# A change to a kernel

A Trainium2 kernel in raw Bass. Each change is traced through the code before it is run; then its result is given, and at the end why.

## The inputs

From the reference program:

~~~python
kernel_name = 'mk_conv_preact_d4_conv_nhwc128_r4_915453'
~~~

The reference program's inputs, by name, type and shape:

~~~text
x: float32 [16, 28, 28, 32]
L0_conv_w_qkv: float32 [32, 96]
L0_conv_b_qkv: float32 [96]
L0_conv_w_proj: float32 [32, 32]
L0_conv_b_proj: float32 [32]
L1_conv_w1: float32 [4, 8, 8]
L1_conv_dw: float32 [3, 3, 1, 32]
L1_conv_in_proj_w: float32 [64, 32]
L1_conv_conv1d_w: float32 [32, 3]
L1_conv_conv1d_b: float32 [32]
L1_conv_x_proj_w: float32 [24, 32]
L1_conv_dt_proj_w: float32 [32, 8]
L1_conv_dt_proj_b: float32 [32]
L1_conv_A_log: float32 [32, 8]
L1_conv_D_param: float32 [32]
L1_conv_out_proj_w: float32 [32, 32]
L1_conv_gamma: float32 [32]
L1_conv_beta: float32 [32]
L1_conv_w2: float32 [4, 8, 8]
L1_conv_wout: float32 [4, 8, 8]
L2_conv_Wa1: float32 [32, 16]
L2_conv_ba1: float32 [16]
L2_conv_Wa2: float32 [32, 16]
L2_conv_ba2: float32 [16]
L2_conv_Wb1: float32 [32, 16]
L2_conv_bb1: float32 [16]
L2_conv_Wb2: float32 [32, 16]
L2_conv_bb2: float32 [16]
L2_conv_ln2_g: float32 [16]
L2_conv_ln2_b: float32 [16]
L2_conv_Wg: float32 [32, 32]
L2_conv_bg: float32 [32]
L2_conv_Wz: float32 [16, 32]
L2_conv_bz: float32 [32]
L3_conv_Wix: float32 [32, 32]
L3_conv_Wim: float32 [32, 32]
L3_conv_Wfx: float32 [32, 32]
L3_conv_Wfm: float32 [32, 32]
L3_conv_Wcx: float32 [32, 32]
L3_conv_Wcm: float32 [32, 32]
L3_conv_Wox: float32 [32, 32]
L3_conv_Wom: float32 [32, 32]
L3_conv_bi: float32 [1, 32]
L3_conv_bf: float32 [1, 32]
L3_conv_bc: float32 [1, 32]
L3_conv_bo: float32 [1, 32]
~~~

## The kernel

This version passes the check below. Parts that the changes do not touch are left out, as marked.

~~~python
import numpy as np
import concourse.bass as bass
from concourse import mybir
from contextlib import ExitStack
F32 = mybir.dt.float32
BF16 = mybir.dt.bfloat16
ALU = mybir.AluOpType
ACT = mybir.ActivationFunctionType
AX = mybir.AxisListType
P = 128
B, H, W, C = 16, 28, 28, 32
G = P // C
J = B // G
T = H * W
N = J * T
SP = 7
LP = T // SP
# ... lines 18 to 23 stand in the diff
NS = N // ST
R, DS = 8, 8
C2 = 16
HT = T // 2
EPS = 1e-5
LN_EXP = "natural_log_exp_and_others"
LN_FINE = "natural_log"
SCALE = HD ** -0.5
(U_Q, U_K, U_V, U_P, U_A, U_B, U_G, U_X, U_M) = (0, 1, 2, 3, 4, 5, 6, 7, 11)
(U_Z, U_X2, U_WO, U_OUT, U_U, U_DL, U_CV, NU) = (15, 16, 17, 18, 19, 22, 23, 32)
def build(nc, a, out):
    ctx = ExitStack()
    with ctx:
        def sb(name, shape, stack=ctx, dtype=F32):
            return stack.enter_context(nc.sbuf_tensor(name, shape, dtype))
        def sem(name):
            return ctx.enter_context(nc.semaphore(name))
        X = sb("X", [P, N])
        XN = sb("XN", [P, N])
        XP = sb("XP", [P, 2, 30 * 30])
        SX = sb("SX", [P, G, 30 * 30])
        W3 = sb("W3", [3 * C, 3, C])
        BD = sb("BD", [P, U_CV, P])
        WBC = sb("WBC", [P, P])
        sel = sb("sel", [3 * C, DS, P], ctx, BF16)
        ident = sb("ident", [P, P])
        bd = sb("bd", [P, G])
        m16 = sb("m16", [P, 16])
        mask8 = sb("mask8", [P, NH])
        m8 = sb("m8", [P, 8])
        maskz = sb("maskz", [P, G])
        WZ = sb("WZ", [P, 8, C])
        VB = sb("VB", [P, P])
        BL = sb("BL", [3 * C, G, C])
        pick = sb("pick", [3 * C, 4, 112], ctx, BF16)
        BAB = sb("BAB", [P, 2, C])
        epsc = sb("epsc", [P, 1])
        early_ln = sb("early_ln", [P, 1])
        ones = sb("ones", [P, 2, C])
        negone = sb("negone", [P, 1])
        vec = sb("vec", [P, 16])
        (V_BQ, V_BK, V_BV, V_BP, V_CB, V_DTB, V_D, V_GA, V_BE, V_BG, V_BZ, V_LG, V_BQS, V_BZF, V_BO) = range(15)
        lnb = sb("lnb", [C2, 1])
        nmr = sb("nmr", [P, J])
        Aneg = sb("Aneg", [P, DS])
        W4 = sb("W4", [P, NU, C])
        wzraw = sb("wzraw", [P, C])
# ... lines 71 to 76 left out
        banks = [pairs[i // 2][:, i % 2, :] for i in range(8)]
# ... lines 78 to 90 left out
        xw = sb("xw", [P, 2, NW, WP], att)
        Qw = sb("Qw", [P, 2, NW, WP], att)
        Ks = sb("Ks", [P, 2, NW, WT], att)
        Km = sb("Km", [P, 2, NW, NH, WT], att)
        Vst = sb("Vst", [P, 2, 2, NW // 2, G, 2, C], att)
        Ts = sb("Ts", [P, G, 8, WT], att)
        Pr = sb("Pr", [P, 2, G, 8, WP], att)
        PT = sb("PT", [P, G, 2, 2, 2 * WT], att)
# ... lines 99 to 129 left out
        X2 = sb("X2", [P, J, T], ssm)
        ssm.close()
        tri = ExitStack()
        Aa = sb("Aa", [P, 64, H], tri)
        Bb = sb("Bb", [P, 64, 32], tri)
        p1 = sb("p1", [P, 4, 512], tri)
        pp = sb("pp", [P, 4, 256], tri)
        Zq = sb("Zq", [P, 2, 448], tri)
        zst = sb("zst", [P, 4, G, H], tri)
        ZT = sb("ZT", [P, 14 * P], tri)
        Gt = sb("Gt", [P, J, T], tri)
        Y = sb("Y", [P, J, T], tri)
        sb("below_sp", [P, 144], tri)
        XR1 = sb("XR1", [P, H, J, 32], tri)
        XR0 = SX[:, :, :].rearrange("p g t -> p (g t)")[:, 0:H * J * 32].rearrange("p (i b k) -> p i b k", i=H, b=J)
        Zc = sb("Zc", [P, 112, C2], tri)
        sb("below_ad", [P, 2356], tri)
        AD = sb("AD", [P, J, 64, H], tri)
        tri.close()
        rec = ExitStack()
        Rt = sb("Rt", [112, 112, C], rec)
        gates = sb("gates", [P, 2, 5, 112], rec)
        hst = sb("hst", [P, 2, 112], rec)
        prods = sb("prods", [P, 2, 112], rec)
        tcn = sb("tcn", [P, 112], rec)
        Os = sb("Os", [112, 2, G, C], rec)
        rec.close()
        s_x = [sem(f"s_x{j}") for j in range(J)]
        s_w = [sem(f"s_w{k}") for k in range(4)]
        s_z0 = sem("s_z0")
        s_mk = sem("s_mk")
        s_mk2 = sem("s_mk2")
        s_v = sem("s_v")
        s_a = sem("s_a")
        s_tr = sem("s_tr")
        s_ev = [sem(f"s_ev{j}") for j in range(J)]
        s_hf = sem("s_hf")
        s_bd = sem("s_bd")
        s_sel = sem("s_sel")
        s_sx = sem("s_sx")
        n_mv, n_rs, xp_r = (sem("n_mv"), sem("n_rs"), sem("xp_r"))
        s_ae = sem("s_ae")
        s_tb = sem("s_tb")
        s_dl = sem("s_dl")
        s_mv = sem("s_mv")
        s_rs = sem("s_rs")
# ... lines 176 to 182 stand in the diff
        c_ = {n: sem("c_" + n) for n in PRODUCTS}
        a_e, a_u, a_l, a_m, a_da, a_rs = sems("a_e a_u a_l a_m a_da a_rs")
        v_b, v_s, v_c, v_cc, v_dl, v_du, v_y1, v_y2, v_nt, v_n0, v_c7 = sems("v_b v_s v_c v_cc v_dl v_du v_y1 v_y2 v_nt v_n0 v_c7")
        y_s, g_ml, g_mid, g_low, g_nt0, g_w, s1z = sems("y_s g_ml g_mid g_low g_nt0 g_w s1z")
        s_cs = [sem(f"s_cs{k}") for k in range(NCS)]
        t_pr, t_g, t_z, t_t, t_o, t_sg, t_gd, t_za, t_q, t_sd, t_ye, t_yg = sems("t_pr t_g t_z t_t t_o t_sg t_gd t_za t_q t_sd t_ye t_yg")
        a_ud, n_x0, n_nm, n_x3, n_sd, l_mv, l_sd, l_nm, l_xn, l_x3 = sems("a_ud n_x0 n_nm n_x3 n_sd l_mv l_sd l_nm l_xn l_x3")
        t_te, t_xr, t_p1, t_zc, t_c, t_v, t_n, t_y, t_x3, t_pp, t_zz, t_rc, t_nm, t_aa, t_nd, t_td = sems("t_te t_xr t_p1 t_zc t_c t_v t_n t_y t_x3 t_pp t_zz t_rc t_nm t_aa t_nd t_td")
        r_z, r_zc, r_zo, r_t, r_x, r_g, r_gc, r_go, r_th = sems("r_z r_zc r_zo r_t r_x r_g r_gc r_go r_th")
        r_in, r_1, r_2, r_c, r_h, r_te, r_o = sems("r_in r_1 r_2 r_c r_h r_te r_o")
        s_out = [sem("s_out0"), sem("s_out1")]
        block = ctx.enter_context(nc.Block())
        def strip(s):
            return bass.ds(s * ST, ST)
        def windows(ap):
            return ap.rearrange("p (r w c) -> p w r c", r=WS, w=NW)
        def by_window(ap):
            return ap.rearrange("p (v y c) -> p v y c", v=NW, y=WS)
        def bcast(ap, axis, n):
            ap = ap.unsqueeze(axis)
            shape = list(ap.shape)
            shape[axis] = n
            return ap.broadcast_to(shape)
        def flat(buf):
            return buf[:, :, :].rearrange("p b t -> p (b t)")
        IMAGE_BANKS = (0, 2, 6, 2)
        def evac_in(eng, j, k):
            m = (4, 3)[k]
            src = banks[IMAGE_BANKS[j] + k][:, 0:LP * m].rearrange("p (s t) -> p s t", s=m)
            dst = X[:, T * j:T * j + T].rearrange("p (t s) -> p s t", s=SP)[:, 4 * k:4 * k + m]
            ins = (eng.activation(dst, src, ACT.Copy) if eng is nc.scalar else eng.tensor_copy(dst, src))
            ins.then_inc(s_ev[j], 1)
        def halves(ap):
            return ap.rearrange("p (h t) -> p h t", h=2)
        PAIR = dict(B=0, conv=2, u=2, delta=2, xB=2, wout=3, out=3, var=3, z=3, x2=3)
        LEAD = dict(conv=0, u=0, delta=1, xB=0)
        PARTS = dict(conv=2, u=2, delta=2)
        def place(name, b):
            return LEAD[name] if b == 0 and name in LEAD else LAST_GROUP.get((name, b), PAIR[name])
        def result(name, b):
            return pairs[place(name, b)][:, :, 0:HT]
        def count(name, b):
            return PARTS.get(name, 1) * (b + 1)
        SPREAD = pairs[0][:, :, :].rearrange("p h t -> p (h t)")[:, 512 - HT:512 + HT]
        STATES = pairs[1][:, :, 0:HT]
        FACTORS = (2, 3, 0, 1)
# ... lines 229 to 235 left out
        def take_z(eng, q):
            dst = Zc[:, :, 4 * q:4 * q + 4].rearrange("p r c -> p c r")
            src = banks[4 + q][:, 0:448].rearrange("p (c r) -> p c r", c=4)
            return eng.activation(dst, src, ACT.Copy) if eng is nc.scalar else eng.tensor_copy(dst, src)
# ... lines 240 to 255 left out
        def load(eng, dst, src, stage=1):
# ... lines 257 to 259 left out
        def col(eng, k, name, off=0, stage=1):
# ... lines 261 to 328 left out
            shifted_copies(0)
            shifted_copies(1)
            c_rows(0, 0, 1, 2, 3)
            shifted_copies(2, (0,))
            c_rows(0, 4)
            shifted_copies(2, (1,))
            c_rows(0, 5)
            shifted_copies(2, (2,))
            c_rows(0, 6, 7)
            c_rows(1, 0, 1, 2)
            shifted_copies(3, (0,))
            c_rows(1, 3)
            shifted_copies(3, (1,))
            c_rows(1, 4)
            shifted_copies(3, (2,))
            c_rows(1, 5, 6, 7)
            c_rows(2, *range(DS))
            c_rows(3, *range(DS))
            eng.wait_ge(t_zz, 3)
            eng.wait_ge(t_sg, 7)
            for b in range(J):
                rows = slice(32 * b, 32 * b + H)
                eng.dma_start(AD[rows, b], Aa[rows]).then_inc(t_aa, 16)
            ov = out.rearrange("b h w c -> (b h w c)").rearrange("(r p c) -> p r c", p=112, c=C)
            def store(t, par):
                eng.wait_ge(r_o, t + 1)
                eng.dma_start(ov[:, bass.ds(t * 4, 4), :], Os[:, par]).then_inc(s_out[par], 16)
            with eng.Fori(0, H // 2) as it:
                store(it * 2, 0)
                store(it * 2 + 1, 1)
            for o in range(2):
                eng.wait_ge(s_out[o], 16 * (H // 2))
        @block.gpsimd
        def _(eng):
            eng.memset(NB[:, 16:18, :], 0.0).then_inc(s_z0, 1)
            eng.memset(ident[:, :], 0.0).then_inc(s_mk, 1)
            for m in (bd, m16, m8):
                eng.memset(m[:, :], 1.0).then_inc(s_mk, 1)
            eng.wait_ge(s_mk, 4)
            eng.affine_select(out=ident[:, :], in_=ident[:, :], compare_op=ALU.not_equal, fill=1.0,
                              base=0, pattern=[[-1, P]], channel_multiplier=1).then_inc(s_mk, 1)
            for m, w, n in ((bd, 32, G), (m16, 8, 16), (m8, 16, 8)):
                eng.affine_select(out=m[:, :], in_=m[:, :], compare_op=ALU.is_ge, fill=0.0,
                                  base=0, pattern=[[-w, n]], channel_multiplier=1).then_inc(s_mk, 1)
            eng.memset(BL[:, :, :], 0.0).then_inc(s_hf, 1)
            eng.wait_ge(s_mk, 8)
# ... lines 375 to 381 stand in the diff
                nxt = not isinstance(s, int) or s + 1 < NS
                np_ = 1 - par
                if nxt:
                    if isinstance(s, int) and s < 1:
                        eng.wait_ge(s_xn, s + 2)
                    if not isinstance(s, int) or s >= 1:
                        eng.wait_ge(v_r, s)
                    eng.tensor_copy(xw[:, np_, :, 0:WT].rearrange("p w (r c) -> p w r c", r=WS),
                                    windows(XN[:, strip(s + 1)])).then_inc(xw_r, 1)
                    eng.wait_ge(k_r, s + 2)
                    if not isinstance(s, int) or s >= 1:
                        eng.wait_ge(s_r, 2 * s)
                    eng.tensor_tensor(Km[:, np_], bcast(Ks[:, np_], 2, NH), bcast(bcast(mask8[:, :], 1, NW), 3, WT),
                                      ALU.mult).then_inc(km_r, 1)
            for s in (-1, 0, 1, 2):
                pool_att(s, s % 2)
            eng.memset(XP[:, :, :], 0.0).then_inc(s_bd, 1)
            with eng.Fori(0, 6) as it:
                pool_att(it * 2 + 3, 1)
                pool_att(it * 2 + 4, 0)
            pool_att(15, 1)
            eng.memset(S1[:, :, 0:2], 0.0).then_inc(s1z, 1)
            def split(k):
                eng.wait_ge(c_["xB"], k + 1)
                two, one = BCf[0:2 * C, k % 2, :], BCf[0:C, k % 2, :]
                eng.tensor_tensor(two, two, upper(two), ALU.subtract).then_inc(g_mid, 1)
                eng.wait_ge(g_mid, k + 1)
                eng.tensor_tensor(one, one, upper(one), ALU.subtract).then_inc(g_low, 1)
            split(0)
            rest = sp[:, SP_C, :]
            def times_c(c, *states):
                for n in states:
                    i = DS * c + n
                    eng.wait_ge(s_cs[i % NCS], 16 * (i // NCS + 1))
                    eng.wait_ge(v_s, 2 * i + 2)
                    if i >= NHC:
                        eng.wait_ge(y_s, i - NHC + 1)
                    eng.tensor_tensor(hC[:, i % NHC, :], Hs[:, i % NHS, :], Cs[i % NCS][:, :], ALU.mult).then_inc(v_c, 1)
            def plus_log(k):
                eng.wait_ge(a_m, k + 1)
                eng.wait_ge(a_l, k + 1)
                eng.tensor_tensor(DL[:, k % 2, :], DL[:, k % 2, :], sp[:, SP_L, :], ALU.add).then_inc(g_ml, 1)
            def delta(k):
                eng.wait_ge(v_cc, k + 1)
                eng.wait_ge(g_ml, k + 1)
                eng.tensor_tensor(DL[:, k % 2, :], DL[:, k % 2, :], rest, ALU.subtract).then_inc(v_dl, 1)
# ... lines 428 to 445 left out
            def later_biases():
# ... lines 447 to 450 left out
                for q in range(3):
                    rows = slice(C * q, C * q + C)
                    eng.wait_ge(g_w, 5 + q)
                    eng.tensor_copy(pick[rows], bcast(ident[rows, C * q:C * q + 4], 2, 112)).then_inc(g_w, 1)
# ... lines 455 to 496 left out
                    eng.wait_ge(t_sg, n - 3)
                fac = p1[:, n % 4].rearrange("p (m t c) -> p m t c", m=16, t=2)
                eng.tensor_tensor(pp[:, n % 4].rearrange("p (m c) -> p m c", m=16), fac[:, :, 0, :], fac[:, :, 1, :],
                                  ALU.mult).then_inc(t_pp, 1)
            def scale_z(b):
                eng.wait_ge(t_rc, b + 1)
                eng.tensor_tensor(image_z(b), image_z(b), bcast(zst[:, 3, b, :], 2, C2), ALU.mult).then_inc(t_n, 1)
            scale_z(0)
            scale_z(1)
            scale_z(2)
            eng.wait_ge(t_gd, 8)
            for q in range(4):
                eng.wait_ge(t_ye, q + 1)
                eng.tensor_tensor(y_rows(Y, 1, q), y_rows(Y, 1, q), y_rows(Gt, 1, q), ALU.mult).then_inc(t_yg, 1)
        @block.scalar
        def _(eng):
            chain = [0]
            def link(ins):
                chain[0] += 1
                ins.then_inc(s_a, 1)
                eng.wait_ge(s_a, chain[0])
            load(eng, W4[:, U_Q:U_V + 1, :].rearrange("p u c -> p (u c)"), rep(a["L0_conv_w_qkv"], 0, C, 3 * C, 3 * C), 0)
            with nc.allow_non_contiguous_dma(reason="small per-channel vectors"):
                for k in range(2):
                    col(eng, V_BQ + k, "L0_conv_b_qkv", C * k, stage=0)
            eng.preload_act_table_set(LN_EXP)
            def gn(j0, j1, turn):
                eng.wait_ge(s_mv, turn)
                link(eng.activation(lnv[:, j0:j1], mv[:, j0:j1, 1], ACT.Ln, bias=epsc[:, 0:1]))
                eng.activation(rstd[:, j0:j1], lnv[:, j0:j1], ACT.Exp, scale=-0.5).then_inc(s_rs, 1)
            def evacuated(j, k):
                eng.wait_ge(s_tr, 2 * j + k + 1)
                evac_in(eng, j, k)
            evacuated(0, 1)
            evacuated(1, 0)
            gn(0, 1, 1)
            evacuated(1, 1)
            loaded(eng, 0)
            eng.wait_ge(s_mk2, 2)
            def act_att(s, par, before_output=None):
                fixed = isinstance(s, int)
                nxt = not fixed or s + 1 < NS
                cur = not fixed or 0 <= s < NS
                prv = not fixed or 1 <= s <= NS
                np_ = 1 - par
                def turned_out(g):
# ... lines 543 to 552 stand in the diff
                    eng.wait_ge(sub_r, 4 * s + g + 1)
# ... lines 554 to 560 stand in the diff
                    if not fixed or s >= 1:
                        eng.wait_ge(s_r, 2 * s)
                    eng.activation(Qw[:, np_, :, 0:WT].rearrange("p w (r c) -> p w r c", r=WS),
                                   windows(banks[4][:, 0:ST]), ACT.Identity,
                                   bias=vec[:, V_BQS:V_BQS + 1], scale=SCALE).then_inc(q_r, 1)
                    if not fixed or s >= 1:
                        eng.wait_ge(km_r, s)
                    eng.activation(Ks[:, np_].rearrange("p w (r c) -> p w r c", r=WS),
                                   windows(banks[4][:, ST:2 * ST]), ACT.Identity,
                                   bias=vec[:, V_BK:V_BK + 1]).then_inc(k_r, 1)
                turned_out(2)
                turned_out(3)
                for g in range(G):
                    exponent(g)
                if nxt:
                    eng.wait_ge(v_r, s + 2)
                    if not fixed or s >= 1:
                        eng.wait_ge(av_r, s)
                    if fixed and s < 0:
                        eng.wait_ge(s_mk2, 3)
                    vb = banks[5 + (par + 1) % 2]
                    for u in range(2):
                        for o in range(2):
                            src = vb[64 * o:64 * o + 64, 0:2 * P].rearrange("p (m e q d) -> p m e q d", m=8, e=2, q=2)[:, :, :, u, :]
                            dst = Vst[64 * u:64 * u + 64, np_, o].rearrange("p v g e n -> p (v g) (e n)")
                            dst = bass.AP(dst.tensor, dst.offset + HD * u, [list(dst.ap[0]), [64, 8], [48, 2], [1, HD]])
                            ins = eng.activation(dst, src, ACT.Copy)
                        ins.then_inc(ring_r, 1)
                if fixed and s < 0:
                    evacuated(3, 1)
                if before_output:
                    before_output()
                if prv:
                    eng.wait_ge(sum_r, s)
                    eng.activation(den[:, :], banks[7][:, 256:256 + ST], ACT.Ln).then_inc(ln_r, 1)
# ... lines 596 to 602 stand in the diff
            act_att(2, 0)
            loaded(eng, 1)
            eng.activation(AE[:, :], AL[:, :], ACT.Exp).then_inc(s_ae, 1)
            with eng.Fori(0, 4) as it:
                act_att(it * 2 + 3, 1)
                act_att(it * 2 + 4, 0)
            def gn_ln(j0, j1, turn):
                eng.wait_ge(n_mv, turn)
                link(eng.activation(lnv[:, j0:j1], mv[:, j0:j1, 1], ACT.Ln, bias=epsc[:, 0:1]))
            def gn_exp(j0, j1):
                eng.activation(rstd[:, j0:j1], lnv[:, j0:j1], ACT.Exp, scale=-0.5).then_inc(n_rs, 1)
            act_att(11, 1)
            gn_ln(0, 2, 1)
            gn_exp(0, 2)
            for s in (12, 13, 14, 15):
                act_att(s, s % 2)
            def silu_conv(b, h):
                eng.wait_ge(p_["conv"], 2 * b + h + 1)
                if b >= 2 and h == 0:
                    eng.wait_ge(p_["u"], 2 * (b - 1))
                    eng.wait_ge(p_["z"], b - 1)
                eng.activation(S1[:, b % 2, 2 + HT * h:2 + HT * h + HT], result("conv", b)[:, h, :], ACT.Silu).then_inc(c_["conv"], 1)
            def silu_u(b, h):
                eng.wait_ge(p_["u"], 2 * b + h + 1)
                eng.activation(US[:, b, columns(h)], result("u", b)[:, h, :], ACT.Silu, bias=vec[:, V_CB:V_CB + 1]).then_inc(c_["u"], 1)
            def silu_z(b):
                eng.wait_ge(p_["z"], b + 1)
                eng.activation(halves(ZS[:, b, :]), result("z", b), ACT.Silu).then_inc(c_["z"], 1)
            def silu_x2(b):
                eng.wait_ge(p_["x2"], b + 1)
                eng.activation(halves(X2[:, b, :]), result("x2", b), ACT.Silu).then_inc(c_["x2"], 1)
            def sp_abs(k, h):
                eng.wait_ge(p_["delta"], 2 * k + h + 1)
                if k and h == 0:
                    eng.wait_ge(v_dl, k)
                eng.activation(sp[:, SP_E, columns(h)], result("delta", k)[:, h, :], ACT.Abs, bias=vec[:, V_DTB:V_DTB + 1]).then_inc(c_["delta"], 1)
            def sp_relu(k):
                if k >= 2:
                    eng.wait_ge(v_du, k - 1)
                eng.activation(halves(DL[:, k % 2, :]), result("delta", k), ACT.Relu, bias=vec[:, V_DTB:V_DTB + 1]).then_inc(a_m, 1)
            def copy_bc(k):
                eng.wait_ge(p_["xB"], k + 1)
                if k >= 2:
                    eng.wait_ge(p_["B"], 2 * DS * (k - 1))
                    eng.wait_ge(v_c, DS * (k - 1))
                eng.activation(halves(BCf[:, k % 2, :]), result("xB", k), ACT.Copy).then_inc(c_["xB"], 1)
# ... lines 649 to 709 left out
            def act_ssm(i):
# ... lines 711 to 731 left out
                elif i < J - 1:
# ... lines 733 to 778 left out
            def turned(j):
# ... lines 780 to 783 left out
                eng.activation(XR1[:, :, j, 0:H].rearrange("p c k -> p k c"), XR0[:, :, j, 0:W], ACT.Copy).then_inc(t_xr, 1)
# ... lines 785 to 839 left out
            def turned_z(n):
# ... lines 841 to 843 left out
                eng.activation(ZT[:, P * first:P * first + m], banks[n][:, 0:m], ACT.Copy).then_inc(t_te, 1)
# ... lines 845 to 892 left out
        def _(eng):
            eng.wait_ge(s_mk, 11)
            def turned_in(j, k):
# ... lines 896 to 899 left out
                for i in range((4, 3)[k]):
                    for g in range(G):
                        ins = eng.matmul(banks[IMAGE_BANKS[j] + k][C * g:C * g + C, LP * i:LP * i + LP],
                                         XT[0:LP, j, g, 4 * k + i, :], ident[0:LP, 0:LP], start=True, stop=True)
                ins.then_inc(s_tr, 1)
            for j in range(2):
                turned_in(j, 0)
                turned_in(j, 1)
            turned_in(2, 0)
            def pe_att(s, par, early=None, late=None):
                fixed = isinstance(s, int)
                nxt = not fixed or s + 1 < NS
                cur = not fixed or 0 <= s < NS
                prv = not fixed or 1 <= s <= NS
                prv2 = not fixed or s >= 2
                np_ = 1 - par
                def scores(part):
                    if not cur:
                        return
                    if part == 0:
                        eng.wait_ge(q_r, s + 1)
                        eng.wait_ge(km_r, s + 1)
                    if not fixed or s >= 1:
                        eng.wait_ge(sub_r, 4 * s - 2 + 2 * part)
                    else:
                        eng.wait_ge(s_ev[2 + part], 2)
                    for pair in range(NW // 2):
                        for e in range(2):
                            for g in (2 * part, 2 * part + 1):
                                half = (g + e) % 2
                                ins = eng.matmul(banks[g][64 * half:64 * half + 64, 196 * pair:196 * pair + 196],
                                                 Qw[C * g:C * g + C, par, 2 * pair + half, :],
                                                 Km[C * g:C * g + C, par, 2 * pair + half].rearrange("p h k -> p (h k)"),
                                                 start=True, stop=True)
                    ins.then_inc(s_r, 1)
                def project():
                    eng.wait_ge(ao_r, s - 1)
                    if nxt:
                        eng.wait_ge(k_r, s + 2)
                    elif s > NS:
                        eng.wait_ge(x1_r, NS - 1)
                    if fixed and s == 2:
                        eng.matmul(banks[4][:, 400:401], BD[:, U_P, :], vec[:, V_BV:V_BV + 1], start=True, stop=True)
                    if fixed and s == NS - 1:
                        eng.wait_ge(x1_r, s - 2)
                        eng.wait_ge(s_tb, 1)
                        for g in range(G):
                            rows = slice(C * g, C * g + C)
                            eng.matmul(banks[4][rows, 400:400 + C], NB[0:R, 17, :], TB[0:R, 16, :], start=True, stop=True)
# ... lines 949 to 970 stand in the diff
                        for e in range(2):
                            for g in range(G):
                                ins = eng.matmul(banks[7][C * g:C * g + C, WT * w:WT * w + WT], Vst[:, np_, w % 2, w // 2, g, e, :],
                                                 PT[:, g, w // 2, e, WT * (w % 2):WT * (w % 2) + WT],
                                                 start=(e == 0), stop=(e == 1))
                    ins.then_inc(av_r, 1)
                    if fixed and s == 1:
                        eng.wait_ge(ones_r, 3)
                    for e in range(2):
                        for g in range(G):
                            ins = eng.matmul(banks[7][C * g:C * g + C, 256:256 + ST], ones[:, e, :], PT[:, g, :, e, :],
                                             start=(e == 0), stop=(e == 1))
                    ins.then_inc(sum_r, 1)
# ... lines 984 to 992 stand in the diff
                    if not fixed or s >= 0:
                        eng.wait_ge(k_r, s + 1)
                    if not fixed or s >= 3:
                        eng.wait_ge(x1_r, s - 2)
                    eng.matmul(banks[4][:, 0:ST], BD[:, U_Q, :], XN[:, strip(s + 1)], start=True, stop=True)
                    eng.matmul(banks[4][:, ST:2 * ST], BD[:, U_K, :], XN[:, strip(s + 1)], start=True, stop=True).then_inc(qk_d, 1)
                if early:
                    early()
                if fixed and s < 0:
                    turned_in(2, 1)
                if prv:
                    transposes(2)
                    transposes(3)
                if prv2:
                    project()
                if late:
                    late()
# ... lines 1010 to 1016 stand in the diff
                                         BD[:, U_V, :], start=True, stop=True)
                    ins.then_inc(v_r, 1)
                if fixed and s < 0:
                    turned_in(J - 1, 0)
                    turned_in(J - 1, 1)
                elif fixed and s == 0:
                    eng.wait_ge(s_ev[2], 2)
                if prv:
                    av()
            pe_att(-1, 1)
            for s in (0, 1, 2):
                pe_att(s, s % 2)
            with eng.Fori(0, 6) as it:
                pe_att(it * 2 + 3, 1)
                pe_att(it * 2 + 4, 0)
            pe_att(15, 1)
            order = []
            def claim(name, b):
                last = [(n, d) for n, d in order if place(n, d) == place(name, b)]
                if last:
                    n, d = last[-1]
                    if not (d == b and (n, name) in (("conv", "u"), ("u", "delta"))):
                        eng.wait_ge(c_[n], count(n, d))
# ... lines 1040 to 1046 stand in the diff
                if parts[0] == 0:
                    claim(name, b)
                for h in parts:
                    ins = eng.matmul(result(name, b)[0:w.shape[-1], h, :], w, rhs[:, HT * h:HT * h + HT], start=True, stop=True)
                if parts[-1] == 1:
                    ins.then_inc(p_[name], 1)
            rows = SX[0:3 * C, :, :].rearrange("p g (y x) -> p g y x", x=30)
            def conv(b, h, taps=(0, 1, 2)):
                if h == 0 and taps[0] == 0:
                    eng.wait_ge(s_sx, 16 * 3 * G * (b + 1))
                    claim("conv", b)
                if b == 0 and h == 0:
                    eng.wait_ge(sub_r, 4 * NS - 2)
                for y in taps:
                    for g in range(G):
                        ins = eng.matmul(row_groups(pairs[place("conv", b)][:, :, 0:HT], h)[g], W3[:, y, :],
                                         rows[:, g, 14 * h + y:14 * h + y + 14, 0:W], start=(y == 0), stop=(y == 2))
                if taps[-1] == 2:
                    ins.then_inc(p_["conv"], 1)
            def inner(b, h, taps=(0, 1, 2)):
                if taps[0] == 0:
                    eng.wait_ge(c_["conv"], 2 * b + h + 1)
                    if h == 0:
                        claim("u", b)
                for tap in taps:
                    ins = eng.matmul(result("u", b)[:, h, :], BD[:, U_U + tap, :], S1[:, b % 2, HT * h + tap:HT * h + tap + HT],
                                     start=(tap == 0), stop=(tap == 2))
                if taps[-1] == 2:
                    ins.then_inc(p_["u"], 1)
            def delta(b, h):
                eng.wait_ge(c_["u"], 2 * b + h + 1)
                if h == 0:
                    claim("delta", b)
                if b == 0:
                    eng.wait_ge(sub_r, 4 * NS)
                    if h == 0:
                        eng.wait_ge(s_dl, 1)
                eng.matmul(result("delta", b)[:, h, :], BD[:, U_DL, :], US[:, b, HT * h:HT * h + HT], start=True, stop=True).then_inc(p_["delta"], 1)
            def gate(b):
                product("z", b, BD[:, U_Z, :], S1[:, b % 2, 2:T + 2])
            def x2(b):
                claim("x2", b)
                img = XP[:, b % 2, :].rearrange("p (y x) -> p y x", x=30)
                for h in range(2):
                    ins = eng.matmul(result("x2", b)[:, h, :].rearrange("p (y x) -> p y x", x=W), BD[:, U_X2, :],
                                     img[:, 14 * h + 1:14 * h + 15, 1:W + 1], start=True, stop=True)
# ... lines 1093 to 1113 left out
            def add_up(src, h, first=False, last=False):
                return eng.matmul(STATES[:, h, :], ident[:, :], src[:, columns(h)], start=first, stop=last)
            def total(c, *states):
                for n in states:
# ... lines 1118 to 1121 left out
                    elif n == 0:
# ... lines 1123 to 1126 left out
            def spare(n, bk):
                for _ in range(n):
                    eng.matmul(banks[bk][:, :], sel[:, 0, :], sel[:, 0:4, :].rearrange("p n c -> p (n c)"), start=True, stop=True)
# ... lines 1130 to 1140 left out
            def pe_ssm(i):
# ... lines 1142 to 1176 left out
                elif i == 1:
# ... lines 1178 to 1212 left out
                elif i == 2:
# ... lines 1214 to 1316 left out
            for n in range(14):
# ... lines 1318 to 1324 left out
                bk = banks[FACTORS[n % 4]]
                for r in range(4):
                    i = 4 * q + r
                    ins = eng.matmul(bk[:, P * r:P * r + P], (XR0, XR1)[side][:, i].rearrange("p b k -> p (b k)"),
# ... lines 1329 to 1352 left out
            def turn_z(p):
                for t in range(7):
                    ins = eng.transpose(banks[2 * p + t // 4][:, P * (t % 4):P * (t % 4) + P],
                                        Zc[:, 56 * p + 8 * t:56 * p + 8 * t + 8, :].rearrange("p r c -> p (r c)"), ident[:, :])
# ... lines 1357 to 1379 left out
            def residual(q):
                if q >= 2:
                    eng.wait_ge(r_o, q - 1)
                for k in range(4):
                    ins = eng.transpose(banks[4 + q % 2][0:112, P * k:P * k + P], X[:, 112 * (4 * q + k):112 * (4 * q + k) + 112], ident[:, :])
# ... lines 1385 to 1414 left out
            def turn(t, par):
# ... lines 1416 to 1420 left out
                eng.transpose(banks[4 + par][0:112, 0:P], hst[:, par, :], ident[:, :]).then_inc(r_t, 1)
# ... lines 1422 to 1456 left out
        def _(eng):
# ... lines 1458 to 1523 left out
                eng.wait_ge(s_tb, 1)
                link(eng.tensor_reduce(omean[:, :], TB[:, 3, :], AX.X, ALU.add))
                link(eng.tensor_scalar(omean[:, :], omean[:, :], 1.0 / C, None, ALU.mult))
                link(eng.tensor_scalar(TB[:, 3, :], TB[:, 3, :], omean[:, 0:1], None, ALU.subtract))
            def gathered():
                eng.tensor_copy(W4[:, U_Z:U_DL, :], TB[:, 0:U_DL - U_Z, :])
                link(eng.tensor_copy(W4[:, U_CV:NU, :], TB[:, U_DL - U_Z:16, :]))
                for x in range(3):
                    rows = slice(C * x, C * x + C)
                    eng.tensor_copy(W3[rows], W4[rows, U_CV + x:NU:3, :])
            def spread_out():
                spread_weights(U_Z, U_DL)
            def projections():
                for q in range(4):
                    s = q // 3
                    eng.tensor_tensor(WBC[:, C * q:C * q + C].rearrange("p (g n) -> p g n", g=G),
                                      bcast(TB[:, 17, R + DS * s:R + DS * s + DS], 1, G), bcast(bd[:, :], 2, DS), ALU.mult)
            def selections():
                for q in range(3):
                    rows = slice(C * q, C * q + C)
                    eng.tensor_copy(sel[rows].rearrange("p n (g c) -> p n g c", g=G),
                                    bcast(ident[rows, rows].rearrange("p (g n) -> p n g", g=G), 3, C))
                eng.tensor_scalar(VB[:, :].rearrange("p (g c) -> p g c", g=G), bcast(bd[:, :], 2, C), 1.0 / C, None, ALU.mult)
                eng.wait_ge(s_ae, 1)
                eng.tensor_scalar(Aneg[:, :], AE[:, :], -1.0, None, ALU.mult).then_inc(s_sel, 1)
            def dve_att(s, par, before_residual=None):
                fixed = isinstance(s, int)
                cur = not fixed or 0 <= s < NS
                prv = not fixed or 1 <= s <= NS
                prv2 = not fixed or s >= 2
                np_ = 1 - par
                def shifted(part):
                    if not cur:
                        return
                    groups = (2 * part, 2 * part + 1)
                    eng.wait_ge(s_r, 2 * s + part + 1)
                    for g in groups:
                        eng.tensor_reduce(mx[:, g, :], banks[g][:, 0:392].rearrange("p (m k) -> p m k", k=WT), AX.X,
                                          ALU.max).then_inc(max_r, 1)
                    for g in groups:
                        eng.wait_ge(max_r, 4 * s + g + 1)
                        if not fixed or s >= 1:
                            eng.wait_ge(exp_r, 4 * (s - 1) + g + 1)
                        eng.tensor_tensor(Ts[:, g, :, :], banks[g][:, 0:392].rearrange("p (m k) -> p m k", k=WT),
                                          bcast(mx[:, g, :], 2, WT), ALU.subtract).then_inc(sub_r, 1)
                def attended():
# ... lines 1570 to 1575 stand in the diff
                shifted(1)
                if before_residual:
                    before_residual()
                if prv2:
                    eng.wait_ge(pj_r, s - 1)
                    if fixed and s == 2:
                        link(eng.tensor_tensor(vec[:, V_BP:V_BP + 1], vec[:, V_BP:V_BP + 1], banks[4][:, 400:401], ALU.add))
                    if fixed and s == NS - 1:
                        eng.tensor_copy(W4[:, U_DL, :], banks[4][:, 400:400 + C])
                        link(eng.tensor_tensor(vec[:, V_BZF:V_BZF + 1], vec[:, V_BZ:V_BZ + 1], banks[4][:, 400 + C:401 + C], ALU.add))
                    xs = X[:, strip(s - 2)]
                    eng.scalar_tensor_tensor(xs, banks[4][:, 0:ST], vec[:, V_BP:V_BP + 1], xs, ALU.add, ALU.add).then_inc(x1_r, 1)
            dve_att(0, 0)
            gn_mean(gn_stats(J - 1, J), 1, J)
            loaded(eng, 3)
            spread_weights(U_P, U_P + 1)
            gn_apply(2, 1, 0, T)
            dve_att(1, 1)
            shaped()
            dve_att(2, 0)
            tapped()
            dve_att(3, 1)
            gn_apply(2, 2, 0, T)
            turned_weights()
            dve_att(4, 0)
            gn_apply(2, 3, 0, T)
            dve_att(5, 1)
            gathered()
            dve_att(6, 0)
            spread_out()
            with eng.Fori(0, 2) as it:
                dve_att(it * 2 + 7, 1)
                dve_att(it * 2 + 8, 0)
            def block_stats(*groups):
                eng.wait_ge(x1_r, NS // J * (groups[-1] + 1))
                for j in groups:
                    ins = column_stats(j)
                link(ins)
                for j in groups:
                    ins = eng.bn_aggr(mv[:, j, :], stats[:, j].rearrange("p h s -> p (h s)"))
                ins.then_inc(n_mv, 1)
            def padded(j, turn):
                eng.wait_ge(n_rs, turn)
                if j < 2:
                    eng.wait_ge(s_bd, 1)
                else:
# ... lines 1622 to 1703 left out
            def dve_ssm(c):
# ... lines 1705 to 1707 left out
                elif c >= 2:
# ... lines 1709 to 1712 left out
                elif c == J - 1:
# ... lines 1714 to 1717 left out
                elif c:
# ... lines 1719 to 1725 left out
                elif c == J - 1:
# ... lines 1727 to 1927 left out
~~~

## The check

Each version is built for the chip and then run in the instruction-level simulator with its race detector on. The run must end, and the outputs must be finite and agree with the reference within bounds. A version can fail by a data race, a semaphore race, a deadlock, NaN or inf, wrong values, a read of memory that it has not written, or a refusal by the build. The simulator fills memory that was never written with NaN and refuses most reads of bytes that still belong to an earlier tile.

## Change 1, to the kernel above

~~~diff
--- before.py
+++ after.py
@@ -18,6 +18,7 @@
 WS = 7
 WT = WS * WS
 WP = 64
+KW = WP + 49
 NH, HD = 4, 8
 NW = W // WS
 ST = WS * W
@@ -176,7 +177,7 @@
         s_xn = sem("s_xn")
         def sems(names):
             return [sem(n) for n in names.split()]
-        qk_d, v_r, s_r, t_r, av_r, pj_r, q_r, k_r, exp_r, ring_r = sems("qk_d v_r s_r t_r av_r pj_r q_r k_r exp_r ring_r")
+        qk_d, v_r, s_r, t_r, av_r, pj_r, q_r, k_r, exp_r, ring_r, t0_r = sems("qk_d v_r s_r t_r av_r pj_r q_r k_r exp_r ring_r t0_r")
         xw_r, km_r, max_r, sub_r, sum_r, ln_r, rec_r, ao_r, x1_r, ones_r = sems("xw_r km_r max_r sub_r sum_r ln_r rec_r ao_r x1_r ones_r")
         PRODUCTS = "conv x2 u z delta xB out var wout".split()
         p_ = {n: sem("p_" + n) for n in PRODUCTS + ["B"]}
@@ -375,7 +376,7 @@
             for m, w, n in ((bd, 32, G), (m16, 8, 16), (m8, 16, 8)):
                 eng.affine_select(out=m[:, :], in_=m[:, :], compare_op=ALU.is_ge, fill=0.0,
                                   base=w - 1, pattern=[[w, n]], channel_multiplier=-1).then_inc(s_mk, 1)
-            for m in (xw, Qw, Vst, Pr):
+            for m in (xw, Qw, Vst, Pr, PT):
                 eng.memset(m[:], 0.0).then_inc(s_mk2, 1)
             eng.wait_ge(s_mk2, 1)
             def pool_att(s, par):
@@ -543,10 +544,10 @@
                     if not prv:
                         return
                     eng.wait_ge(t_r, 4 * (s - 1) + g + 1)
-                    if g == 0 and (not fixed or s >= 2):
+                    if g == 1 and (not fixed or s >= 2):
                         eng.wait_ge(sum_r, s - 1)
-                    eng.activation(PT[:, g].rearrange("p a b (o q) -> p (a b o) q", o=2),
-                                   banks[5 + (par + 1 + g) % 2][:, :].rearrange("p (m k) -> p m k", k=WP)[:, :, 0:WT], ACT.Copy).then_inc(ring_r, 1)
+                    eng.activation(PT[0:KW, g].rearrange("p a b (o q) -> p (a b o) q", o=2),
+                                   banks[5 + (par + 1 + g) % 2][0:KW, :].rearrange("p (m k) -> p m k", k=WP)[:, :, 0:WT], ACT.Copy).then_inc(ring_r, 1)
                 def exponent(g):
                     if not cur:
                         return
@@ -554,7 +555,6 @@
                     if not fixed or s >= 2:
                         eng.wait_ge(t_r, 4 * (s - 2) + g + 1)
                     eng.activation(Pr[:, par, g, :, 0:WT], Ts[:, g, :, :], ACT.Exp).then_inc(exp_r, 1)
-                turned_out(0)
                 turned_out(1)
                 if nxt:
                     eng.wait_ge(qk_d, s + 2)
@@ -596,7 +596,7 @@
                     eng.wait_ge(ln_r, s)
                     eng.activation(den[:, :], den[:, :], ACT.Exp, scale=-1.0).then_inc(rec_r, 1)
             act_att(-1, 1)
-            eng.wait_ge(s_mk2, 4)
+            eng.wait_ge(s_mk2, 5)
             act_att(0, 0)
             gn(1, J, 2)
             act_att(1, 1)
@@ -949,22 +949,25 @@
                             eng.matmul(banks[4][rows, 400 + C:401 + C], wzn[:, :], lnb[:, :], start=True, stop=True)
                     eng.matmul(banks[4][:, 0:ST], BD[:, U_P, :], AO[:, par, :], start=True, stop=True).then_inc(pj_r, 1)
                 last = fixed and s == NS
-                base = 6 * (s - 1) + 4 - (2 if last else 0)
+                base = 5 * (s - 1) + 4 - (2 if last else 0)
                 def transposes(g):
                     eng.wait_ge(exp_r, 4 * (s - 1) + g + 1)
                     if g == 0:
                         eng.wait_ge(ring_r, base if last else base - 2)
                     elif g == 1:
                         eng.wait_ge(ring_r, base)
+                    elif g == 2:
+                        eng.wait_ge(t0_r, s)
                     else:
-                        eng.wait_ge(ring_r, base + g - 1)
+                        eng.wait_ge(ring_r, base + 1)
                     bk = banks[5 + (par + 1 + g) % 2]
                     for k in range(4):
-                        pg = Pr[:, np_, g, 2 * k:2 * k + 2, :].rearrange("p h k -> p (h k)")
-                        ins = eng.transpose(bk[:, P * k:P * k + P], pg, ident[:, :])
+                        pg = Pr[0:KW, np_, g, 2 * k:2 * k + 2, :].rearrange("p h k -> p (h k)")[:, 0:KW]
+                        ins = eng.transpose(bk[0:KW, P * k:P * k + KW], pg, ident[0:KW, 0:KW])
                     ins.then_inc(t_r, 1)
                 def av():
-                    eng.wait_ge(ring_r, base + G)
+                    eng.wait_ge(t0_r, s)
+                    eng.wait_ge(ring_r, base + 3)
                     if not fixed or s >= 2:
                         eng.wait_ge(ao_r, s - 1)
                     for w in range(NW):
@@ -984,9 +987,9 @@
                 if prv:
                     transposes(0)
                 scores(0)
-                scores(1)
                 if prv:
                     transposes(1)
+                scores(1)
                 if nxt:
                     if fixed and s < 1:
                         eng.wait_ge(s_xn, s + 2)
@@ -1010,7 +1013,7 @@
                 if nxt:
                     eng.wait_ge(xw_r, s + 2)
                     if prv:
-                        eng.wait_ge(ring_r, base + 3)
+                        eng.wait_ge(ring_r, base + 2)
                     for v in range(NW // 2):
                         ins = eng.matmul(banks[5 + (par + 1) % 2][:, P * v:P * v + P],
                                          xw[:, np_, 2 * v:2 * v + 2].rearrange("p o k -> p (o k)"),
@@ -1040,7 +1043,8 @@
                     if n == "delta":
                         eng.wait_ge(a_m, d + 1)
                 elif place(name, b) >= 2:
-                    eng.wait_ge(ring_r, 6 * NS)
+                    eng.wait_ge(ring_r, 5 * NS)
+                    eng.wait_ge(t0_r, NS)
                     eng.wait_ge((x1_r, ao_r)[place(name, b) - 2], NS)
                 order.append((name, b))
             def product(name, b, w, rhs, parts=(0, 1)):
@@ -1570,6 +1574,12 @@
                     eng.wait_ge(rec_r, s - 1)
                     eng.tensor_tensor(windows(AO[:, par, :]), by_window(banks[7][:, 0:ST]),
                                       by_window(den[:, :]), ALU.mult).then_inc(ao_r, 1)
+                if prv:
+                    eng.wait_ge(t_r, 4 * (s - 1) + 1)
+                    if prv2:
+                        eng.wait_ge(sum_r, s - 1)
+                    eng.tensor_copy(PT[0:KW, 0].rearrange("p a b (o q) -> p (a b o) q", o=2),
+                                    banks[5 + (par + 1) % 2][0:KW, :].rearrange("p (m k) -> p m k", k=WP)[:, :, 0:WT]).then_inc(t0_r, 1)
                 shifted(0)
                 if prv2:
                     attended()
~~~

### Trace

1. The diff, hunk by hunk.
- `KW = WP + 49` = 113 is new.
- Semaphore `t0_r` is new.
- The Pool memset loop gains `PT`, so `s_mk2` reaches 5.
- ACT `turned_out`: the `sum_r` wait moves from g = 0 to g = 1, and rows shrink to 0:113 of `PT` and of banks 5/6.
- `turned_out(0)` is dropped from ACT.
- ACT waits `s_mk2` 5 instead of 4.
- PE: `base` goes from 6 to 5 per step. g = 2 waits `t0_r`, g = 3 waits `base + 1`, and transposes become 113 x 113. `av` waits `t0_r` and `base + 3`.
- PE issues `transposes(1)` before `scores(1)`.
- The V product waits `base + 2`.
- `claim` waits `ring_r` 5*NS and `t0_r` NS.
- DVE gains a copy of group 0 from bank 5/6 to `PT[0:KW, 0]`, incrementing `t0_r`.

2. Ring counts. ACT increments `ring_r` in each `turned_out` and twice in the V block (one `ins.then_inc(ring_r, 1)` per u).
- Step -1 gives 2 and step 0 gives 2. Step 1 starts at 4, and `base` = 5*0+4 = 4.
- Each of steps 1 to 14 adds 3+2 = 5, so step 8 starts at 39 = 5*7+4.
- N = 4*784 = 3136 and ST = 7*28 = 196, so NS = 16. Step 15 has `nxt` false and adds 3. Step 16 starts at 4+70+3 = 77 = 5*15+4-2.
- The end value is 80 = 5*16, as `claim` expects. `t0_r` ends at 16, one increment for each of steps 1 to 16.
The constants agree at both ends.

3. Bank reuse. The bank of group g is `5 + (par + 1 + g) % 2`. At step 3 (par 1) groups 0, 2 and V use bank 5, and groups 1 and 3 use bank 6. `base` is 14.
- `transposes(0)` at step 3 writes bank 5, last used in step 2 (par 0) by groups 1 and 3. It waits 12, which is step 2's start of 9 plus three copies out, so `turned_out(3)` is done.
- `transposes(1)` writes bank 6, last used by step 2's V. It waits 14, so both V increments are in.
- `transposes(2)` overwrites group 0 in bank 5. `eng.wait_ge(t0_r, s)` with s = 3 needs DVE's third copy, which is step 3's own.
- `transposes(3)` overwrites group 1 and waits 15, the first ACT copy of the step, `turned_out(1)`.
- V overwrites group 2 and waits 16, `turned_out(2)`.
- `av` waits 17 and `t0_r` 3, so all four groups of `PT` are in place.
At step 1, `transposes(0)` waits 2, which is V of step -1, read from bank 5. At step 16 both `transposes(0)` and `transposes(1)` wait 77. Step 15 had no V, so 77 covers its `turned_out(3)` and `turned_out(2)`. No PE write meets a DVE or ACT read of the same bank.

4. Does the DVE copy overwrite a `PT` that PE still reads? The readers are the `av` and sum products of step s-1, ending with `sum_r` = s-1. DVE waits `sum_r, s - 1` when `prv2`. ACT waits it at g = 1, ahead of g = 2 and 3 in its own queue. At s = 1 there is no earlier reader. The sum products follow the `av` products, and the Trainium skill's TensorE page has matmuls complete in program order, so `sum_r` also covers the `av` reads. Closed.

5. Is the data complete at 113 rows? A transpose takes two heads of 64 key slots. Keys sit at 0..48 and 64..112, and queries of the two windows sit at the same positions across partitions. `[:, 0:KW]` keeps indices 0..112 both ways. The copy reads columns 0..48 of each 64-chunk, at most 64+48 = 112 inside each 128 block, and all of these were written by `bk[0:KW, P * k:P * k + KW]`. Input [113, 113] with identity `ident[0:KW, 0:KW]` matches output [113, 113], starting at partition 0. Only key pads and query pads are dropped.

6. What do `av` and the sum contract over? They take all 128 rows of `PT[:, g, ...]`, so rows 113..127 matter: a NaN there times a zero in `Vst` would be NaN. The new memset covers all of `PT`, and no printed attention write touches those rows. Rows 49..63 receive the transposed zero pads of `Pr`, memset once and never written by `exponent`, which writes only 0:WT. The finite zeros hold.

7. Is the memset ordered before the copies? The memset order is xw, Qw, Vst, Pr, PT. ACT's waits for 2 and 3 still name Qw and Vst. ACT waits 5 before `act_att(0)`, whose exponents raise `exp_r`. PE's `transposes(0)` at step 1 waits `exp_r` 1 and then raises `t_r`, and DVE waits `t_r` 1. So DVE's first `PT` write follows the memset through that chain. PE's reads follow it as well.

8. Could the early memset hit memory that another tensor still uses, such as `XT`, read by PE until step -1? The allocation of `XT` and the lines around the `att` stack are left out. The printed order places `PT` straight after `Pr`, itself memset at the same time. No printed line shows an overlap, so this remains an unseen risk and not a finding.

9. Deadlock, step 3 by hand.
- PE: `transposes(0)` needs `exp_r` 9 (ACT step 2) and ring 12 (ACT step 2). `scores(0)` needs `sub_r` 10 from DVE step 2. `transposes(1)` needs ring 14 from ACT step 2. `scores(1)` needs `sub_r` 12 from DVE step 2.
- DVE step 3: the copy needs `t_r` 9 and `sum_r` 2, both raised without DVE step 3. Then `shifted(0)` needs `s_r` 7, `attended` needs `rec_r` 2 from the end of ACT step 2, and `shifted(1)` needs `s_r` 8.
- ACT step 3: `turned_out(1)` needs `t_r` 10. Q needs `qk_d` 5, which PE issues after `scores(1)`. `turned_out(2)` needs `t_r` 11, which hangs on `t0_r` 3 from the head of DVE's step.
Does ACT step 2's V block depend on `scores(1)` or the copy of step 3? It needs `v_r` 4 from PE step 2 and `av_r` 2 from PE step 2, which need only `t0_r` 2. No cycle.

10. DVE work between steps could now hold PE back. At step 1, DVE first runs the norm of image 3. That needs `gn(1, J, 2)`, which ACT issues after `act_att(0)` and before `act_att(1)`, so nothing waits on `t0_r` 1. At step 11, ACT's `gn_ln` sits after `act_att(11)`, whose exponents already need DVE's step 11 `shifted`, so the copy was issued before that. Step 16 has no `shifted`. The DVE calls around it are left out, so that part cannot be checked.

11. Step edges. At s = 0, `prv` is false, so DVE and ACT copy nothing and the swapped PE order changes nothing: `scores(1)` still waits `s_ev[3]`. At s = 17, `prv` is false, so no `t0_r` wait occurs. In the loops `prv` and `prv2` are true for s = 3 and up, and `par` is a plain integer.

12. Legality. The DVE copy reads PSUM fp32 and writes SBUF fp32, one input, starting at partition 0, shape [113, 8, 49] on both sides. The Trainium skill's PSUM page lets VectorE read PSUM, and for this copy a collision needs another engine on the same bank and quadrant. ACT reads group 1 in the other bank. The Pool memset is into SBUF. One more semaphore leaves the printed names below the 256 on the core, of which some are reserved. SBUF does not grow.

13. `exponent(g)` overwrites `Pr[:, par]` after `t_r` 4(s-2)+g+1, the last transpose that read it. `t_r` still goes up by four a step in group order. `claim` for pairs 2 and 3 (banks 4 to 7) now covers the DVE reader by `t0_r` 16.

14. Weighing. No fault follows from the printed lines. The riskiest new access is DVE's read of the group 0 bank and write of `PT`, closed by `eng.wait_ge(t0_r, s)` before `transposes(2)` and by `eng.wait_ge(sum_r, s - 1)` on DVE. What remains open is the unseen placement of `PT` and the unseen calls near step 16. The forecast is a pass.

Verdict before the run: it passes the check (chance of passing: 85 in 100).

### Result

The version passed the check. It also gave the right result on a Trainium2 chip.

## Why change 1 passed

A near version failed with a data race:

~~~text
RaceCondition: Serialization hazard (Pool instruction with Q7 core 6 writing SBUF partitions 96-111 then Pool instruction with Q7 core 0 writing SBUF partitions 96-111): the earlier instruction is Pool instruction #22 and engine Pool is only synchronized with Pool instructions through #14 when the current instruction issues; two Q7 cores both reading, or both writing, the same 16 SBUF partitions at the same time can corrupt data and hang the Pool engine (seen on trn2 hardware). Make the Pool engine wait for the earlier instruction's completion before it issues the current one.
Earlier instruction:
[cut]
~~~

From that version to this one:

~~~diff
--- before.py
+++ after.py
@@ -377,5 +377,5 @@
                 eng.affine_select(out=m[:, :], in_=m[:, :], compare_op=ALU.is_ge, fill=0.0,
                                   base=w - 1, pattern=[[w, n]], channel_multiplier=-1).then_inc(s_mk, 1)
-            for m in (xw, Qw, Vst, Pr, PT[96:P]):
+            for m in (xw, Qw, Vst, Pr, PT):
                 eng.memset(m[:], 0.0).then_inc(s_mk2, 1)
             eng.wait_ge(s_mk2, 1)
~~~

The place where this could most easily have broken is the added Pool memset. In `for m in (xw, Qw, Vst, Pr, PT):` the memsets follow each other with no wait between them. The first wait after them is `eng.wait_ge(s_mk2, 1)`, which comes once the loop is done.

`PT` is declared `[P, G, 2, 2, 2 * WT]`, so `eng.memset(m[:], 0.0)` starts at partition 0, as the memsets of the other four full-height tiles do. Each Q7 core then gets the same 16 partitions in every memset, and core 6 alone writes 96-111.

The near version wrote `PT[96:P]`. The cores are counted from the operand's start partition, so core 0 took partitions 96-111. The message names core 6 and then core 0 writing 96-111, with Pool synchronized only through #14 while the earlier instruction is #22. That earlier instruction is likely one of the full-height memsets just before. The deciding rule comes from the message: two cores both writing the same 16 partitions need a completion wait between them.

The full memset also keeps rows 113 to 127 of `PT` zero for the 128-row `av` and sum products. The copies out are ordered by `t_r`, `sum_r`, `ring_r` and `t0_r`.

The trace in hindsight. The forecast was right. Steps 3, 4 and 6 decided it: `t0_r` guards the bank, `sum_r` guards `PT`, and the memset guards rows 113 to 127. The counts 4, 14, 39, 77 and 80 recount correctly.

Step 12 is not false, but it closes the Pool memset with "into SBUF". It never asks which Q7 core writes which partitions beside its neighbours, and the near version broke exactly there. Step 7 lists the memset order and misses the same point.

Step 8 (placement of `PT`) and step 10 (calls near step 16) rested on left-out lines. The passing run shows no race or deadlock from either in the simulator, and the chip run gave the right result. Step 10 also misnames the DVE work before step 1: the printed calls there include `gn_mean(gn_stats(J - 1, J), 1, J)` and `gn_apply(2, 1, 0, T)`, while `gn_apply(2, 3, 0, T)` comes only before `dve_att(5, 1)`. Its conclusion does not depend on the image, because ACT issues `gn(1, J, 2)` before `act_att(1, 1)`.

To carry over. When a Pool memset is added beside other Pool instructions with no wait between them, compare the start partitions of the operands: the same start keeps each Q7 core on its own 16 partitions, while a slice starting at 96 puts core 0 where core 6 was writing.
